# A change to a kernel

A Trainium2 kernel in raw Bass. Each change is traced through the code before it is run; then its result is given, and at the end why.

## The inputs

From the reference program:

~~~python
kernel_name = 'mk_adaln_ffn_d1_seqx_r4_4a0a41'
~~~

The reference program's inputs, by name, type and shape:

~~~text
x: float32 [2, 1024, 256]
cond_1024: float32 [2, 256]
L0_cond_Wx: float32 [256, 256]
L0_cond_Wh: float32 [256, 256]
L0_cond_b: float32 [256]
L0_ffn_gate_w: float32 [8, 256]
L0_ffn_wg: float32 [8, 1024, 256]
L0_ffn_wu: float32 [8, 1024, 256]
L0_ffn_wd: float32 [8, 256, 1024]
~~~

## The kernel

This version passes the check below. Parts that the changes do not touch are left out, as marked.

~~~python
from contextlib import ExitStack
import concourse.bass as bass
from concourse import mybir
F32 = mybir.dt.float32
F16 = mybir.dt.float16
I32 = mybir.dt.int32
ALU = mybir.AluOpType
ACT = mybir.ActivationFunctionType
AX = mybir.AxisListType
P = 128
SCALE = 16.0
NEG = -3.0e38
PAD = 8
TURN_ROWS_AT = (3, 4)
TANH_AT, RANK_AT, X_HI_AT = 12, 14, 22
TICKS = 19
FIRST = 32
START, PERIOD, HALF_T = 208 + FIRST, 24, 12
R = 64
WIDE, WIDE_FIRST = 30, 6
FRONT_AT = range(FIRST + 25, FIRST + 121, 12)
UNITS, FIRST_UNITS, FIRST_STEPS = 14, 24, 6
SILU_AT, HI_AT = (2, 8), (5, 11)
MUL_AT, LO_AT = (4, 10), (6, 0)
YT_AT, WEIGH_AT, X_OUT_AT = 12, (15, 18), (21, 22)
Y_TURN_AT, X_TURN_AT = (13, 14), (19, 20)
SLICE_AT, TAKE_AT, SHIFT_AT, PASS_AT = (7, 8, 9, 11), 19, (13, 14), 15
ADD_AT, SCATTER_AT = (16, 22), (0, 3, 6, 9)
EXTRA = 2
LAST_SCATTERS = (-10, -6, -4, -1)
def build(nc, xT, x, h0T, wx, wh, bias, gateT, w_all, tok0, out):
    B, T, D = x.shape
    H = wh.shape[0]
    E = gateT.shape[2]
    KC = H // P
    TOK = B * T
    STEPS = P // B
    N = T + FIRST
    NBLK = -(-N // STEPS)
    WCOL = w_all.shape[2]
    INNER = WCOL // (3 * KC)
    IC = INNER // P
    HC = IC // 2
    GU = KC * 2 * INNER
    QW = HC * R
    CHUNK = 512
    NCH = E * WCOL // CHUNK
    RING = 4
    REGION = TOK + P
    ROWP = H + PAD
    RT = 22
    NPAIR = (N - START) // PERIOD
    DYN = NPAIR + EXTRA
    J = E // 2
    W = 2 * TOK // R + J
    WL = W + 1
    BIG = 1.0e6
    SEEDS = -(-STEPS // 3) * 2 * B
    assert KC == 2 and B == 2 and HC * R * 2 == 512 and (N - START) % PERIOD == 0 and START - FIRST > 2 * NCH
    assert 2 * HC * KC * 3 == 2 * HALF_T * 2 and PERIOD == 2 * HALF_T and STEPS * B == P
    assert FIRST * B == R and N - (NBLK - 1) * STEPS == FIRST
    rows_dram = nc.dram_tensor("expert_rows", (E * REGION, ROWP), F32, kind="Internal").ap()
    rows_by_expert = rows_dram.rearrange("(e s) c -> s e c", e=E)
    w_cols = w_all.rearrange("p e c -> p (e c)")
    def pair_of(n):
        return divmod(n - START, PERIOD)
    def busy_act(n):
        p, o = pair_of(n)
        if p < -1 or (p == -1 and o not in X_OUT_AT):
            return False
        return o % HALF_T in SILU_AT + HI_AT or o in X_OUT_AT + WEIGH_AT + (YT_AT,)
    def rows_at(blk):
        return [tt for tt in range(5, STEPS) if not busy_act(blk * STEPS + tt)][:4]
    def late(blk):
        return max(1, rows_at(blk)[3] + 1 - RANK_AT)
    def first(blk):
        return 0 if blk else FIRST
    def x_hi_at(blk):
        if blk == 0:
            return FIRST + 3
        return [tt for tt in range(X_HI_AT, STEPS) if not busy_act(blk * STEPS + tt)][0]
    def scatter_steps(blk):
        n = blk * STEPS + TICKS + 1 + late(blk)
        if blk == NBLK - 1:
            return [max(n, N + k) for k in LAST_SCATTERS]
        return [m for m in range(n, n + 2 * PERIOD) if (m - START) % PERIOD in SCATTER_AT][:4]
    def count_step(blk):
        return scatter_steps(blk)[0] - 1 if blk == NBLK - 1 else scatter_steps(blk)[3] - 3
    def scattered(groups):
        return 64 * groups - 32 * (groups > 0) - 32 * (groups == NBLK)
    def pieces(blk):
        return (2, 3) if blk == 1 else (0, 1) if blk == NBLK else (0, 1, 2, 3)
    def slice_step(p):
        return START + (p - 1) * PERIOD + SLICE_AT[0]
    def counted(p):
        n = slice_step(p)
        return sum(count_step(blk) < n for blk in range(1, NBLK))
    with ExitStack() as ctx:
        def sb(name, shape, dt):
            return ctx.enter_context(nc.sbuf_tensor(name, shape, dt))
        def ps(name, shape, dt):
            return ctx.enter_context(nc.psum_tensor(name, shape, dt))
        def sem(name):
            return ctx.enter_context(nc.semaphore(name))
        w_hi = sb("w_hi", [P, E, WCOL], F16)
        w_lo = sb("w_lo", [P, E, WCOL], F16)
        w_hi_cols = w_hi[:].rearrange("p e c -> p (e c)")
        w_lo_cols = w_lo[:].rearrange("p e c -> p (e c)")
        ident32 = sb("ident32", [P, P], F32)
        ident16 = sb("ident16", [P, P], F16)
        tri = sb("tri", [P, P], F16)
        all1 = sb("all1", [P, P], F16)
        wh_hi = sb("wh_hi", [P, 2, H], F16)
        wh_lo = sb("wh_lo", [P, 2, H], F16)
        wh_hi_cols = wh_hi[:].rearrange("p k n -> p (k n)")
        early = sb("early", [P, 4 * H + P], F32)
        wx_hi = early[:, 0:H].bitcast(F16).rearrange("p (k n) -> p k n", k=2)
        wx_lo = early[:, H:2 * H].bitcast(F16).rearrange("p (k n) -> p k n", k=2)
        xt = early[:, 2 * H:3 * H].rearrange("p (k n) -> p k n", k=2)
        x_hi = early[:, 3 * H:3 * H + P].bitcast(F16).rearrange("p (k n) -> p k n", k=2)
        x_lo = early[:, 3 * H + P:4 * H].bitcast(F16).rearrange("p (k n) -> p k n", k=2)
        b_sb = sb("b_sb", [P, 2], F32)
        seed_cols = early[:, 4 * H:4 * H + SEEDS]
        seed = seed_cols.rearrange("p (t c b) -> p t c b", c=2, b=B)
        h0 = sb("h0", [P, 2, B], F32)
        hi = sb("hi", [P, 2, 2, P], F16)
        lo = sb("lo", [P, 2, 2, P], F16)
        h32 = sb("h32", [P, 8], F32)
        gate_hi = sb("gate_hi", [P, 2, E], F16)
        gate_lo = sb("gate_lo", [P, 2, E], F16)
        rev = sb("rev", [P, E], F32)
        base = sb("base", [P, E], F32)
        seen = sb("seen", [P, 2, E], F16)
        lg = sb("lg", [P, E], F32)
        lg2 = sb("lg2", [P, E], F32)
        pick = sb("pick", [P, E], F32)
        oh1 = sb("oh1", [P, E], F32)
        oh2 = sb("oh2", [P, E], F32)
        chosen = sb("chosen", [P, E], F16)
        here = sb("here", [P, 2], F32)
        rank = sb("rank", [P, E], F32)
        st = sb("st", [P, 8], F32)
        slot = sb("slot", [R, 2, 2], I32)
        tok = sb("tok", [P, 1], F32)
        rows = sb("rows", [P, 2, ROWP], F32)
        rows16 = rows[:, :, 0:H].bitcast(F16)
        meta = rows[:, :, H:H + 2]
        pad = sb("pad", [P, ROWP], F32)
        trash = sb("trash", [P, 1], F32)
# ... lines 150 to 192 left out
        bank = [ps(f"bank{n}", [P, 512], F32) for n in range(8)]
        xw = bank[0:3]
# ... lines 195 to 215 left out
        s_zh = sem("hi_products_done")
        s_clr = sem("xw_seeded")
# ... lines 218 to 220 left out
        s_pre = sem("preact")
        s_hi = sem("h_hi")
        s_h32 = sem("h_full")
        s_lo = sem("h_lo")
# ... lines 225 to 247 left out
        s_sil = sem("silu_done")
        s_hid = sem("hidden_done")
        s_hhi = sem("hT_hi_done")
        s_hlo = sem("hT_lo_done")
        s_d = sem("down_done")
        s_yt = sem("yT_copied")
        s_yb = sem("y_turned")
        s_y = sem("y_weighed")
        s_scat = sem("y_added")
        s_scat_last = sem("y_added_last")
        block = ctx.enter_context(nc.Block())
        def preact(n):
            blk, t = divmod(n, STEPS)
            c = blk % 2 * P + t // 3 * 2 * B
            return xw[n % 3][:, c:c + 2 * B]
        def fixed(v):
            return isinstance(v, int)
        def wide(p):
            return fixed(p) and p < WIDE
        def expert(p, half):
            return (p + WIDE_FIRST) % E if wide(p) else 2 * (p % (E // 2)) + half
        def parts(p):
            return p if wide(p) else 2 * p - WIDE
        LISTED, ENDS = 13, 10
        def end_of(eng, j):
            return eng.value_load(ends[0:1, j:j + 1], min_val=1 + j, max_val=W) + DYN
        def end_of_all(eng):
            eng.wait_ge(s_ls, ENDS)
            return end_of(eng, J - 1)
        def split_of(blk, tt):
            n = blk * STEPS + tt - 4 - FIRST
            return n if 0 <= n < 2 * NCH else None
        def half_stage(n):
            return stage[:, n // 2 % RING, (n % 2) * CHUNK // 2:(n % 2 + 1) * CHUNK // 2]
        @block.sync
        def _(sp):
# ... lines 284 to 289 left out
            def load_x(blk):
                sp.wait_ge(s_xlo, blk)
                sp.dma_start(xt, xT[:, :, blk * P:(blk + 1) * P]).then_inc(s_x, 16)
            def load_chunk(c):
                if c >= RING:
                    sp.wait_ge(s_cl, 2 * (c - RING + 1))
                sp.dma_start(stage[:, c % RING], w_cols[:, c * CHUNK:(c + 1) * CHUNK]).then_inc(s_st[c % RING], 16)
            def load_pair(p, groups):
                sp.wait_ge(s_sc, scattered(groups))
                sp.wait_ge(s_row, p + 1 if fixed(p) else set_count)
                if not fixed(p) or p > 0:
                    sp.wait_ge(s_xtp, 2 * p if fixed(p) else turned_count)
                    sp.wait_ge(s_tk, 3 * p if fixed(p) else taken_count)
                for half in range(2):
                    row = sp.value_load(row_now[0:1, half:half + 1], min_val=0, max_val=E * REGION - R)
                    sp.dma_start(xrow[half * R:(half + 1) * R, :], rows_dram[bass.ds(row, R), :]).then_inc(s_xrow, 16)
            sp.wait_ge(s_prep, 5)
            for c in range(RING):
# ... lines 308 to 311 left out
            for n in range(FIRST, N):
# ... lines 313 to 320 left out
                if n == START + 1:
                    sp.dma_start(out[0:TOK, :], x.rearrange("b t d -> (b t) d")).then_inc(s_acc, 16)
                    sp.dma_start(out[TOK:TOK + P, :], pad[:, 0:H]).then_inc(s_acc, 16)
                if tt == max(X_HI_AT, first(blk)) + 8 and blk + 2 < NBLK:
                    load_x(blk + 2)
                if o == SLICE_AT[1] and p >= -1:
# ... lines 327 to 329 left out
            for p in range(NPAIR + 1, DYN):
                load_pair(p, NBLK - 1)
            load_pair(DYN, NBLK)
            end = end_of_all(sp)
            set_count = sp.alloc_register("set_count")
# ... lines 335 to 339 left out
            with sp.Fori(DYN + 1, end + 1) as p:
                load_pair(p, NBLK)
                sp.reg_add(set_count, set_count, 1)
                sp.reg_add(turned_count, turned_count, 2)
# ... lines 344 to 346 left out
        def _(pe):
            def xw_mm(blk, r, n):
                m, k = n // 6, n // 3 % 2
                w, xpart = ((wx_hi, x_hi), (wx_hi, x_lo), (wx_lo, x_hi))[n % 3]
                t0 = (r - blk * STEPS) % 3
                steps = len(range(t0, STEPS, 3))
                c = blk % 2 * P
                dst = xw[r][:, c:c + P].rearrange("p (t c b) -> p t c b", c=2, b=B)[:, 0:steps, m, :]
                mv = xpart[:, k, :].rearrange("p (t b) -> p t b", b=B)[:, t0:STEPS:3, :]
                return pe.matmul(dst, w[:, k, m * P:(m + 1) * P], mv, start=False, stop=False, skip_group_check=True)
            def next_xw(blk, tt):
                each = 1 if blk else 2
                n = tt - x_hi_at(blk) - 2
                if n == 0:
                    pe.wait_ge(s_xlo, blk + 2)
                if 0 <= n < 36 // each:
                    for k in range(each):
                        mm = xw_mm(blk + 1, (blk * STEPS + tt + 2) % 3, n // 3 * each + k)
                    if n == 36 // each - 1:
                        mm.then_inc(s_xw, 1)
                    return each
                return 0
            def hi_products(n):
                blk, tt = divmod(n - 1, STEPS)
                pe.wait_ge(s_hi, n - FIRST + 1)
                for w in (wh_hi, wh_lo):
                    for m in range(2):
                        for k in range(2):
                            mm = pe.matmul(preact(n)[:, B * m:B * m + B], w[:, k, m * P:(m + 1) * P],
                                           hi[:, blk % 2, k, B * tt:B * tt + B], start=False, stop=False,
                                           skip_group_check=True)
                mm.then_inc(s_zh, 1)
            def logits(i, g):
                if g > 0:
                    pe.wait_ge(s_cnt, g)
                else:
                    pe.wait_ge(s_prep, 5)
                n = 0
                for k in range(2):
                    for hp, gp in ((hi, gate_hi), (hi, gate_lo), (lo, gate_hi)):
                        mm = pe.matmul(p_lg, hp[:, i, k, :], gp[:, k, :], start=(n == 0), stop=(n == 5))
                        n += 1
                mm.then_inc(s_lg, 1)
            def turn_rows(i, g, part):
                pe.wait_ge(s_rt, g * RT + 1)
                src = lo if part else hi
                for k in range(2):
                    c = part * H + k * P
                    mm = pe.transpose(p_rows[:, c:c + P], src[:, i, k, :], ident16[:])
                mm.then_inc(s_tr, 1)
            def ranks(i, g):
                pe.wait_ge(s_rows, g * 4 + 4)
                pe.wait_ge(s_rt, g * RT + 13)
                pe.matmul(p_rank, tri[:], chosen[:], start=True, stop=False)
                pe.matmul(p_rank, all1[:], seen[:, i, :], start=False, stop=True)
                pe.matmul(p_cnt, all1[:], seen[:, 1 - i, :], start=False, stop=True,
                          skip_group_check=True).then_inc(s_rk, 1)
            def route(i, g, tt):
                blk = g + 1
                if tt == 0:
                    logits(i, g)
                    return 6
                if tt in TURN_ROWS_AT:
                    turn_rows(i, g, TURN_ROWS_AT.index(tt))
                    return 4
                if tt == RANK_AT + late(blk):
                    ranks(i, g)
                    return 3
                return 0
            def turn_x(p, part):
                if part == 0:
                    pe.wait_ge(s_xrow, 32 * (p + 1))
                    if not fixed(p) or p > 1:
                        pe.wait_ge(s_y, parts(p - 1))
                for c in range(KC * part, KC * part + KC):
                    mm = pe.transpose(p_x[:, c * P:(c + 1) * P], xrow16[:, c * P:(c + 1) * P], ident16[:])
                mm.then_inc(s_xtp, 1)
            def turn_y(p, m):
                if m == 0:
                    pe.wait_ge(s_yt, p + 1)
                    pe.wait_ge(s_xt, 2 * p + 4)
                mm = pe.transpose(p_y[:, m * P:(m + 1) * P], yT[:, m * P:(m + 1) * P], ident32[:])
                if m == 1:
                    mm.then_inc(s_yb, 1)
            def gate_up(p, half, e, up, g, n0, n1):
                q = 2 * p + half
# ... lines 433 to 449 left out
                if n1 == each * 3 * KC:
                    mm.then_inc(s_u if up else s_g, 1)
            def down(p, half, e, g, n0, n1):
                q = 2 * p + half
# ... lines 454 to 461 left out
                for n in range(n0, n1):
# ... lines 463 to 466 left out
                    mm = pe.matmul(p_yT[:, a:a + cols], w[:, e, col:col + P],
                                   part[half][:, g * QW + c * cols:g * QW + (c + 1) * cols], start=(opens and n == 0),
                                   stop=(closes and n % 6 == 5 and c == each - 1), skip_group_check=True)
                if n1 == each * 6:
                    mm.then_inc(s_d, 1)
            def keep_warm(dst, n):
                while n > 0:
                    pe.matmul(dst[:, 0:min(n, 4) * R], wh_hi[:, 0, 0:P], wh_hi_cols[:, 0:min(n, 4) * R],
                              start=False, stop=True, skip_group_check=True)
                    n -= 4
            def heavy(n):
                return pair_of(n)[1] in Y_TURN_AT + X_TURN_AT or (n >= STEPS and n % STEPS in (0,) + TURN_ROWS_AT)
            def tile(p, o, n):
                half, w = divmod(o, HALF_T)
                part, sub = divmod(w, 2)
                fewer = HALF_T + 2 * (heavy(n ^ 1) - heavy(n))
                n0, n1 = (2 * HALF_T - fewer, 2 * HALF_T) if sub else (0, fewer)
                pq, hq = (p, 0) if half else (p - 1, 1)
                t = pq if part in (2, 5) else p
                if t < 0:
                    return 0
                if wide(t):
                    m0, m1 = n0 // 2, n1 // 2
                else:
                    m0, m1 = n0, n1
                if part in (2, 5):
                    down(pq, hq, expert(pq, hq), part // 3, m0, m1)
                else:
                    gate_up(p, half, expert(p, half), int(part in (1, 4)), part // 3, m0, m1)
                return n1 - n0
            def free_cols(o):
                part = o % HALF_T // 2
                if part in (2, 5):
                    return p_yT[:, 2 * P:4 * P]
                dst = p_u if part in (1, 4) else p_g
                return dst[:, 0:QW] if part // 3 else dst[:, QW:2 * QW]
            def step(blk, i, tt):
                n = blk * STEPS + tt
                p, o = pair_of(n)
                last = blk == NBLK - 1
                pi, pt = (i, tt - 1) if tt else (1 - i, STEPS - 1)
                if not last and tt - first(blk) in (2, 3, 4):
                    pe.wait_ge(s_clr, 3 * blk + tt - first(blk) + 2)
                if n + 1 < N:
                    hi_products(n + 1)
                else:
                    pe.wait_ge(s_hi, T + 1)
                pe.wait_ge(s_lo, n - FIRST + 1)
                for m in range(2):
                    for k in range(2):
                        mm = pe.matmul(preact(n)[:, B * m:B * m + B], wh_hi[:, k, m * P:(m + 1) * P],
                                       lo[:, pi, k, B * pt:B * pt + B], start=False, stop=False, skip_group_check=True)
                mm.then_inc(s_pre, 1)
                units = 0
                if p >= 0:
                    units += tile(p, o, n)
                if not last:
                    units += next_xw(blk, tt)
                if blk:
                    units += route(1 - i, blk - 1, tt)
                if p >= 1 and o in Y_TURN_AT:
                    turn_y(p - 1, Y_TURN_AT.index(o))
                    units += 4
                if p >= -1 and o in X_TURN_AT:
                    turn_x(p + 1, X_TURN_AT.index(o))
                    units += 4
                if p >= 0:
                    keep_warm(free_cols(o), (FIRST_UNITS if n < START + FIRST_STEPS else UNITS) - units)
            pe.wait_ge(s_c, 1)
            for r in range(3):
                mm = pe.matmul(xw[r][:, 0:2 * P].rearrange("p (a c) -> p a c", a=2), all1[:],
                               all1[:].unsqueeze(1).to_broadcast([P, 2, P]), start=True, stop=True,
                               skip_group_check=True)
            mm.then_inc(s_bits, 1)
            for n in range(15):
                pe.matmul(bank[(3, 4, 6)[n % 3]][:].rearrange("p (a c) -> p a c", a=4), all1[:],
                          all1[:].unsqueeze(1).to_broadcast([P, 4, P]), start=True, stop=True, skip_group_check=True)
            pe.wait_ge(s_whi, 1)
            pe.wait_ge(s_prep, 2)
            pe.wait_ge(s_xlo, 1)
            pe.wait_ge(s_clr, 3)
            for r in range(3):
                for n in range(12):
                    mm = xw_mm(0, r, n)
            mm.then_inc(s_xw, 1)
            pe.wait_ge(s_whi, 2)
            pe.wait_ge(s_prep, 3)
            pe.wait_ge(s_cp, 5)
            hi_products(FIRST)
            for n in range(FIRST, N):
                step(n // STEPS, n // STEPS % 2, n % STEPS)
            ALL = HC * 6
            def finish_pair(p, e):
                for g in range(2):
                    down(p, 1, e, g, 0, ALL)
            def both(p, half, e, g):
                for up in range(2):
                    gate_up(p, half, e, up, g, 0, ALL)
            def whole_pair(p, j, between=None):
                ea, eb = 2 * j, 2 * j + 1
                both(p, 0, ea, 0)
                for m in range(2):
                    turn_y(p - 1, m)
                both(p, 0, ea, 1)
                both(p, 1, eb, 0)
                if between is not None:
                    between()
                both(p, 1, eb, 1)
# ... lines 575 to 578 left out
                finish_pair(p, eb)
            g = NBLK - 1
            pe.wait_ge(s_hi, T + 1)
            pe.wait_ge(s_lo, T + 1)
            logits(g % 2, g)
            finish_pair(NPAIR - 1, expert(NPAIR - 1, 1))
# ... lines 585 to 587 left out
            ends_of = [pe.alloc_register(f"end_of_loop{j}") for j in range(J - 1)]
            to = []
            def load_ends():
                pe.wait_ge(s_ls, ENDS)
                three = pe.value_load(ends2[0:1, 1:2], min_val=1, max_val=(W << 16) + (W << 8) + W)
                last = end_of(pe, J - 1)
                for j, reg in enumerate(ends_of):
                    if j:
                        pe.reg_alu(reg, three, 8 * j, ALU.logical_shift_right)
                        pe.reg_alu(reg, reg, 255, ALU.bitwise_and)
                    else:
                        pe.reg_alu(reg, three, 255, ALU.bitwise_and)
                    to.append(pe.snap(reg, donate=True, min_val=1 + j, max_val=W) + DYN)
                to.append(last)
# ... lines 602 to 610 left out
        def _(act):
            def copy_rows(g, n):
                act.wait_ge(s_tr, g * 2 + 2)
                if n == 0 and g > 0:
                    act.wait_ge(s_sc, scattered(g))
                cols = slice((n % 2) * H, (n % 2 + 1) * H)
                act.copy(rows16[:, n // 2, cols], p_rows[:, cols]).then_inc(s_rows, 1)
            def tanh_weight(g):
                act.wait_ge(s_rt, g * RT + 10)
                act.activation(st[:, 6:7], st[:, 5:6], ACT.Tanh, scale=0.5 / SCALE).then_inc(s_tanh, 1)
            def x_out(p, part):
                act.wait_ge(s_xtp, 2 * p + 2)
                if not fixed(p):
                    act.wait_ge(s_u, 4 * p)
                elif p > 1:
                    act.wait_ge(s_u, 4 * p - 4)
                xs = x_Tb if fixed(p) and p < DYN and p % 2 else x_Ta
                act.copy(xs[:, KC * part:KC * (part + 1), :].rearrange("p c t -> p (c t)"),
                         p_x[:, KC * part * P:KC * (part + 1) * P]).then_inc(s_xt, 1)
            def silu(p, half, g):
                q = 2 * p + half
                act.wait_ge(s_g, 2 * q + g + 1)
                if not fixed(q) or q:
                    act.wait_ge(s_hlo, 2 * q + g - 1)
                act.activation(hid[:, g * QW:(g + 1) * QW], p_g[:, g * QW:(g + 1) * QW],
                               ACT.Silu, scale=1 / SCALE).then_inc(s_sil, 1)
            def hidden_hi(p, half, g):
                q = 2 * p + half
                act.wait_ge(s_hid, 2 * q + g + 1)
                if not fixed(q) or q > 1:
                    act.wait_ge(s_d, 2 * q + g - 3)
                act.copy(hT_hi[half][:, g * QW:(g + 1) * QW], hid[:, g * QW:(g + 1) * QW]).then_inc(s_hhi, 1)
            def copy_yT(p):
                act.wait_ge(s_d, 4 * p + 4)
                if not fixed(p) or p:
                    act.wait_ge(s_yb, p)
                act.copy(yT, p_yT[:, 0:2 * P]).then_inc(s_yt, 1)
            def weigh(p, half):
                if half == 0:
                    act.wait_ge(s_yb, p + 1)
                    act.wait_ge(s_yb, p + 1)
                act.wait_ge(s_mt, 2 * parts(p) + 2 * half + 2)
                part = slice(0, P) if wide(p) else slice(half * R, (half + 1) * R)
                act.activation(y_sb[part, :], p_y[part, :], ACT.Copy,
                               scale=weight_now[part, 0:1]).then_inc(s_y, 1)
            def split(n):
                c, cols = n // 2, slice(n * CHUNK // 2, (n + 1) * CHUNK // 2)
                act.wait_ge(s_st[c % RING], 16 * (c // RING + 1))
                act.activation(w_hi_cols[:, cols], half_stage(n), ACT.Copy, scale=SCALE).then_inc(s_ch, 1)
            def hi_of(n):
                blk, tt = divmod(n, STEPS)
                act.wait_ge(s_zh, n - FIRST + 1)
                src = preact(n).rearrange("p (c b) -> p c b", c=2)
                act.activation(hi[:, blk % 2, :, B * tt:B * tt + B], src, ACT.Tanh, scale=1 / SCALE).then_inc(s_hi, 1)
            def step(blk, i, tt):
                n = blk * STEPS + tt
                p, o = pair_of(n)
                if n + 1 < N:
                    hi_of(n + 1)
                act.wait_ge(s_pre, n - FIRST + 1)
                act.activation(h32[:, 4 * (tt % 2):4 * (tt % 2) + 4], preact(n), ACT.Tanh,
                               scale=1 / SCALE).then_inc(s_h32, 1)
                if p >= 0:
                    half, w = divmod(o, HALF_T)
                    if p == 0 and o == SILU_AT[0]:
                        act.wait_ge(s_cl, 2 * NCH)
                    if w in SILU_AT:
                        silu(p, half, SILU_AT.index(w))
                    if w in HI_AT:
                        hidden_hi(p, half, HI_AT.index(w))
                    if p >= 1 and o == YT_AT:
                        copy_yT(p - 1)
                    if p >= 1 and o in WEIGH_AT and (o == WEIGH_AT[0] or not wide(p - 1)):
                        weigh(p - 1, WEIGH_AT.index(o))
                if p >= -1 and o in X_OUT_AT:
                    x_out(p + 1, X_OUT_AT.index(o))
                if blk:
                    if tt in rows_at(blk):
                        copy_rows(blk - 1, rows_at(blk).index(tt))
                    if tt == TANH_AT:
                        tanh_weight(blk - 1)
                if blk < NBLK - 1 and tt == x_hi_at(blk):
                    act.wait_ge(s_x, 16 * (blk + 2))
                    act.wait_ge(s_xw, blk + 1)
                    act.copy(x_hi, xt).then_inc(s_xhi, 1)
                if split_of(blk, tt) is not None:
                    split(split_of(blk, tt))
            act.dma_start(wh_sb, wh.rearrange("(k p) n -> p k n", p=P)).then_inc(s_wh, 16)
            act.wait_ge(s_c, 1)
            act.activation(st[:, 7:8], all1[:, 0:1], ACT.Silu)
            act.wait_ge(s_wx, 32)
            act.activation(wx_hi, wx_sb, ACT.Copy, scale=SCALE).then_inc(s_whi, 1)
            act.wait_ge(s_x, 16)
            act.copy(x_hi, xt).then_inc(s_xhi, 1)
            act.wait_ge(s_wh, 16)
            act.activation(wh_hi[:], wh_sb, ACT.Copy, scale=SCALE).then_inc(s_whi, 1)
            act.wait_ge(s_h0, 16)
            act.copy(hi[:, 0, :, R - B:R], h0[:]).then_inc(s_hi, 1)
            hi_of(FIRST)
            for n in range(FIRST, N):
                step(n // STEPS, n // STEPS % 2, n % STEPS)
            def nothing(n):
                pass
            def whole_pair(p, between=nothing):
                silu(p, 0, 0)
                between(0)
                hidden_hi(p, 0, 0)
                silu(p, 0, 1)
                between(1)
                weigh(p - 1, 0)
                hidden_hi(p, 0, 1)
                silu(p, 1, 0)
                weigh(p - 1, 1)
                between(2)
# ... lines 725 to 729 left out
                copy_yT(p)
            g = NBLK - 1
            def rows_and_weight(n):
                if n < 2:
                    copy_rows(g, 2 * n)
                    copy_rows(g, 2 * n + 1)
                else:
                    tanh_weight(g)
# ... lines 738 to 747 left out
        def _(v):
            def present(g):
                return here[:, 0:1] if g == 0 else here[:, 1:2] if g == NBLK - 1 else None
            def route(i, g, tick):
                def done(k):
                    v.wait_ge(s_rt, g * RT + k)
                def op(o):
                    o.then_inc(s_rt, 1)
# ... lines 756 to 825 left out
            def count(g):
                v.wait_ge(s_rk, g + 1)
                v.tensor_tensor(have[:], p_cnt, base[:], ALU.add).then_inc(s_cnt, 1)
            def make_slice(p, k, es=None):
                if es is None:
                    es = slice(expert(p, 0), expert(p, 1) + 1)
# ... lines 832 to 834 left out
                if k == 0:
# ... lines 836 to 839 left out
                    if fixed(p):
                        v.wait_ge(s_cnt, NBLK if p == DYN else NBLK - 1 if p > NPAIR else counted(p))
                    v.scalar_tensor_tensor(out=upto2[:], in0=begin, scalar=float(P if wide(p) else R), in1=limit,
                                           op0=ALU.add, op1=ALU.min).then_inc(s_sl, 1)
                elif k == 1:
                    v.wait_ge(s_sl, 5 * p + 1)
                    if wide(p):
                        v.tensor_tensor(row_now[:], upto2[0:1, :], row_off[:], ALU.add).then_inc(s_row, 1)
                    else:
                        v.tensor_scalar(row_now[:], upto2[0:1, :], -float(R), None, ALU.add).then_inc(s_row, 1)
                    v.tensor_tensor(pos2[:], upto2[:], in_wide[:] if wide(p) else in_half[:], ALU.add).then_inc(s_sl, 1)
                elif k == 2:
                    v.wait_ge(s_sl, 5 * p + 2)
                    v.tensor_tensor(val2[:], pos2[:], begin, ALU.is_ge).then_inc(s_sl, 1)
                else:
                    v.wait_ge(s_sl, 5 * p + 3)
                    v.tensor_reduce(valid[:], val2[:], AX.X, ALU.add).then_inc(s_sl, 1)
                    v.tensor_copy(taken[:, es], upto2[:, 0:1] if wide(p) else upto2[:]).then_inc(s_sl, 1)
            def whole_slice(p, es=None):
                for k in range(4):
                    make_slice(p, k, es)
            def listed_slice(p):
                j = v.value_load(which[0:1, bass.ds(p - DYN, 1)], min_val=0, max_val=J - 1)
                whole_slice(p, bass.ds(j * 2, 2))
            def make_list(k):
                e3 = early[:, 0:J * J].rearrange("p (i j) -> p i j", i=J)
                if k == 0:
                    v.wait_ge(s_cnt, NBLK)
                    v.wait_ge(s_sl, 5 * DYN)
                    o = v.scalar_tensor_tensor(out=need[:], in0=have[:], scalar=float(R - 1), in1=taken[:],
# ... lines 870 to 900 left out
            def times_up(p, half, g):
                q = 2 * p + half
                v.wait_ge(s_sil, 2 * q + g + 1)
                v.wait_ge(s_u, 2 * q + g + 1)
                part = hid[:, g * QW:(g + 1) * QW]
                v.scalar_tensor_tensor(out=part, in0=p_u[:, g * QW:(g + 1) * QW], scalar=1 / SCALE, in1=part,
                                       op0=ALU.mult, op1=ALU.mult).then_inc(s_hid, 1)
            def hidden_lo(p, half, g):
                q = 2 * p + half
                v.wait_ge(s_hhi, 2 * q + g + 1)
                cols = slice(g * QW, (g + 1) * QW)
                v.tensor_tensor(hT_lo[half][:, cols], hid[:, cols], hT_hi[half][:, cols],
                                ALU.subtract).then_inc(s_hlo, 1)
            def take(p):
                v.wait_ge(s_xrow, 32 * (p + 1))
                v.tensor_scalar(off_row[:], xrow[:, H:H + 1], trash[:, 0:1], None, ALU.subtract).then_inc(s_tk, 1)
                if not fixed(p) or p:
                    v.wait_ge(s_mv, p)
                v.tensor_copy(meta_in[:, 1:2], xrow[:, H + 1:H + 2]).then_inc(s_tk, 1)
                v.wait_ge(s_tk, 3 * p + 1)
                v.wait_ge(s_sl, 5 * p + 4)
                v.scalar_tensor_tensor(out=meta_in[:, 0:1], in0=off_row[:], scalar=valid[:, 0:1], in1=trash[:],
                                       op0=ALU.mult, op1=ALU.add).then_inc(s_tk, 1)
            def pass_on(p):
                v.wait_ge(s_tk, 3 * p + 3)
                if not fixed(p) or p:
                    v.wait_ge(s_mt, 2 * parts(p))
                v.tensor_copy(meta_mid[:], meta_in[:]).then_inc(s_mv, 1)
# ... lines 929 to 941 left out
            def split(n):
                v.wait_ge(s_ch, n + 1)
                cols = slice(n * CHUNK // 2, (n + 1) * CHUNK // 2)
                v.scalar_tensor_tensor(out=w_lo_cols[:, cols], in0=half_stage(n), scalar=SCALE,
                                       in1=w_hi_cols[:, cols], op0=ALU.mult, op1=ALU.subtract).then_inc(s_cl, 1)
            def tile(p, o):
                half, w = divmod(o, HALF_T)
                if p >= 0 and w in MUL_AT:
                    times_up(p, half, MUL_AT.index(w))
                if p >= 0 and w == LO_AT[0]:
                    hidden_lo(p, half, 0)
                if w == LO_AT[1] and (p > 0 or (p == 0 and half)):
                    hidden_lo(p if half else p - 1, 1 - half, 1)
                if o in SLICE_AT:
                    make_slice(p + 1, SLICE_AT.index(o))
                if p >= 1 and o in SHIFT_AT and (o == SHIFT_AT[0] or not wide(p - 1)):
                    shift(p - 1, SHIFT_AT.index(o))
                if p >= 0 and o == PASS_AT:
                    pass_on(p)
                if o == TAKE_AT:
                    take(p + 1)
            def step(blk, i, tt):
                n = blk * STEPS + tt
                p, o = pair_of(n)
                last = blk == NBLK - 1
                v.wait_ge(s_h32, n - FIRST + 1)
                v.tensor_tensor(lo[:, i, :, B * tt:B * tt + B],
                                h32[:, 4 * (tt % 2):4 * (tt % 2) + 4].rearrange("p (c b) -> p c b", c=2),
                                hi[:, i, :, B * tt:B * tt + B], ALU.subtract).then_inc(s_lo, 1)
                if tt - first(blk) < 3 and not last:
                    v.tensor_copy(xw[n % 3][:, (1 - i) * P:(1 - i) * P + SEEDS], seed_cols).then_inc(s_clr, 1)
                if not last and tt == x_hi_at(blk) + 1:
                    v.wait_ge(s_xhi, blk + 2)
                    v.tensor_tensor(x_lo, xt, x_hi, ALU.subtract).then_inc(s_xlo, 1)
                if tt and split_of(blk, tt - 1) is not None:
                    split(split_of(blk, tt - 1))
                if tt == 0 and blk and split_of(blk - 1, STEPS - 1) is not None:
                    split(split_of(blk - 1, STEPS - 1))
                if p >= -1:
                    tile(p, o)
                if blk:
                    tick = tt if tt < RANK_AT else tt - late(blk)
                    if tt < RANK_AT or tick >= RANK_AT:
                        route(1 - i, blk - 1, tick)
                    if n == count_step(blk):
                        count(blk - 1)
                if n >= N - 4:
                    make_slice(NPAIR + 1, n - (N - 4))
            v.memset(all1[:], 1.0).then_inc(s_c, 1)
            v.memset(seen[:], 0.0).then_inc(s_c, 1)
            v.memset(rows[:, :, H:], 0.0)
            for half in range(2):
                v.memset(here[half * R:(half + 1) * R, 1 - half:2 - half], 1.0)
# ... lines 995 to 997 left out
            v.wait_ge(s_wx, 32)
            v.tensor_scalar(seed, b_sb[:].unsqueeze(1).unsqueeze(3).to_broadcast([P, SEEDS // (2 * B), 2, B]),
                            SCALE, None, ALU.mult).then_inc(s_prep, 1)
            v.wait_ge(s_prep, 1)
            v.wait_ge(s_bits, 1)
            for r in range(3):
                v.tensor_copy(xw[r][:, 0:SEEDS], seed_cols).then_inc(s_clr, 1)
            v.wait_ge(s_whi, 1)
            v.scalar_tensor_tensor(out=wx_lo, in0=wx_sb, scalar=SCALE, in1=wx_hi,
                                   op0=ALU.mult, op1=ALU.subtract).then_inc(s_prep, 1)
            v.wait_ge(s_xhi, 1)
            v.tensor_tensor(x_lo, xt, x_hi, ALU.subtract).then_inc(s_xlo, 1)
            v.wait_ge(s_whi, 2)
            v.scalar_tensor_tensor(out=wh_lo[:], in0=wh_sb, scalar=SCALE, in1=wh_hi[:],
                                   op0=ALU.mult, op1=ALU.subtract).then_inc(s_prep, 1)
            v.wait_ge(s_hi, 1)
            v.tensor_tensor(lo[:, 0, :, R - B:R], h0[:], hi[:, 0, :, R - B:R], ALU.subtract).then_inc(s_lo, 1)
            v.wait_ge(s_gate, 32)
            v.tensor_scalar(gate_hi[:], gate_sb, SCALE, None, ALU.mult).then_inc(s_prep, 1)
            v.wait_ge(s_prep, 4)
            v.scalar_tensor_tensor(out=gate_lo[:], in0=gate_sb, scalar=SCALE, in1=gate_hi[:],
# ... lines 1019 to 1021 left out
            v.tensor_copy(in_half[0:R, 0:1], hrow[0:R, 0:1]).then_inc(s_c, 1)
            v.tensor_scalar(in_wide[0:R, 0:1], hrow[0:R, 0:1], -float(R), None, ALU.add).then_inc(s_c, 1)
            v.tensor_scalar(in_wide[R:P, 1:2], hrow[R:P, 0:1], -float(R), None, ALU.add).then_inc(s_c, 1)
            v.tensor_scalar(in_half[R:P, 1:2], hrow[R:P, 0:1], -float(R), None, ALU.add).then_inc(s_c, 1)
            v.tensor_copy(taken[:], base[:]).then_inc(s_c, 1)
            v.wait_ge(s_c, 7)
            for n in range(FIRST, N):
                step(n // STEPS, n // STEPS % 2, n % STEPS)
            def nothing(n):
                pass
# ... lines 1032 to 1051 left out
            def lists(k0, k1):
                for k in range(k0, k1):
                    make_list(k)
# ... lines 1055 to 1059 left out
            def count_and_place(n):
                if n == 5:
                    count(g)
                    for tick in (15, 16, 17):
                        route(g % 2, g, tick)
                if n == 6:
                    route(g % 2, g, 18)
                    route(g % 2, g, 19)
                    lists(0, 1)
                    whole_slice(DYN, slice(0, 2))
            def list_pairs(n):
                if n >= 1:
                    lists((1, 2, 3, 4, 5, 9)[n - 1], (2, 3, 4, 5, 9, LISTED)[n - 1])
# ... lines 1073 to 1082 left out
        def _(pool):
            def iota(out, pattern, base_, mult=0):
                return pool.iota(out, pattern, base=base_, channel_multiplier=mult,
                                 allow_small_or_imprecise_dtypes=True)
# ... lines 1087 to 1107 left out
            iota(hcol[:], [[1, WL]], 0).then_inc(s_padc, 1)
            def scatter_rows(blk, n, at=None):
                half, k = divmod(n, 2)
                if at is not None:
                    pool.wait_ge(s_hi, at - FIRST + 1)
                pool.wait_ge(s_rt, RT * blk)
                pool.indirect_dma_start(rows_dram, bass.IndirectOffsetOnAxis(ap=slot[:, half, k:k + 1], axis=0),
                                        rows[half * R:(half + 1) * R, k, :], None).then_inc(s_sc, 16)
            def add_half(p, half, weighed, added, s=s_scat):
                pool.wait_ge(s_acc, 32)
                pool.wait_ge(s_y, weighed)
                pool.wait_ge(s_scat, added)
                part = slice(half * R, (half + 1) * R)
                pool.indirect_dma_start(out, bass.IndirectOffsetOnAxis(ap=place_now[:, half:half + 1], axis=0),
                                        y_sb[part, :], None, compute_op=ALU.add).then_inc(s, 16)
            def add_static(p, half):
                if not wide(p):
                    add_half(p, half, parts(p) + half + 1, 16 * parts(p) + 16 * half)
                elif half == 0:
                    pool.wait_ge(s_acc, 32)
                    pool.wait_ge(s_y, parts(p) + 1)
                    pool.wait_ge(s_scat, 16 * parts(p))
                    pool.indirect_dma_start(out, bass.IndirectOffsetOnAxis(ap=place_wide[:, 0:1], axis=0),
                                            y_sb[:], None, compute_op=ALU.add).then_inc(s_scat, 16)
            for n in range(FIRST, N):
                blk, tt = divmod(n, STEPS)
# ... lines 1134 to 1159 left out
def kernel(x, cond_1024, L0_cond_Wx, L0_cond_Wh, L0_cond_b, L0_ffn_gate_w, L0_ffn_wg, L0_ffn_wu, L0_ffn_wd):
# ... lines 1161 to 1168 left out
    def chunks(m):
        return np.ascontiguousarray(m.reshape(kc, P, *m.shape[1:]).swapaxes(0, 1))
# ... lines 1171 to 1186 left out
    args = [nc.dram_tensor(k, v.shape, mybir.dt.from_np(v.dtype), kind="ExternalInput").ap() for k, v in arrays.items()]
    out = nc.dram_tensor("out", (b * t + P, d), F32, kind="ExternalOutput").ap()
# ... lines 1189 to 1192 left out
~~~

## The check

Each version is built for the chip and then run in the instruction-level simulator with its race detector on. The run must end, and the outputs must be finite and agree with the reference within bounds. A version can fail by a data race, a semaphore race, a deadlock, NaN or inf, wrong values, a read of memory that it has not written, or a refusal by the build. The simulator fills memory that was never written with NaN and refuses most reads of bytes that still belong to an earlier tile.

## Change 1, to the kernel above

~~~diff
--- before.py
+++ after.py
@@ -12,7 +12,8 @@
 NEG = -3.0e38
 PAD = 8
 TURN_ROWS_AT = (3, 4)
-TANH_AT, RANK_AT, X_HI_AT = 12, 14, 22
+TANH_AT, RANK_AT, X_HI_AT = 12, 14, 16
+LEAD = 3
 TICKS = 19
 FIRST = 32
 START, PERIOD, HALF_T = 208 + FIRST, 24, 12
@@ -78,7 +79,10 @@
     def x_hi_at(blk):
         if blk == 0:
             return FIRST + 3
-        return [tt for tt in range(X_HI_AT, STEPS) if not busy_act(blk * STEPS + tt)][0]
+        copies = rows_at(blk)
+        at = [tt for tt in range(X_HI_AT, STEPS) if tt not in copies and not busy_act(blk * STEPS + tt)][0]
+        assert at + 2 + 36 <= STEPS - LEAD
+        return at
     def scatter_steps(blk):
         n = blk * STEPS + TICKS + 1 + late(blk)
         if blk == NBLK - 1:
@@ -123,8 +127,8 @@
         seed_cols = early[:, 4 * H:4 * H + SEEDS]
         seed = seed_cols.rearrange("p (t c b) -> p t c b", c=2, b=B)
         h0 = sb("h0", [P, 2, B], F32)
-        hi = sb("hi", [P, 2, 2, P], F16)
-        lo = sb("lo", [P, 2, 2, P], F16)
+        state = sb("state", [P, 2, 2, 2, P], F16)
+        lo, hi = state[:, 0], state[:, 1]
         h32 = sb("h32", [P, 8], F32)
         gate_hi = sb("gate_hi", [P, 2, E], F16)
         gate_lo = sb("gate_lo", [P, 2, E], F16)
@@ -260,6 +264,20 @@
             blk, t = divmod(n, STEPS)
             c = blk % 2 * P + t // 3 * 2 * B
             return xw[n % 3][:, c:c + 2 * B]
+        def state_at(n):
+            blk, t = divmod(n, STEPS)
+            return blk % 2, B * t
+        def h32_at(n):
+            return h32[:, 2 * B * (n % 2):2 * B * (n % 2 + 1)]
+        def seeds(n):
+            blk, t = divmod(n, STEPS)
+            return blk < NBLK - 1 and t - first(blk) < 3
+        def two(first, second):
+            step = second.offset - first.offset
+            if step < 0:
+                return None
+            rows, cols = first.ap
+            return bass.AP(first.tensor, first.offset, [list(rows), [step, 2], list(cols)])
         def fixed(v):
             return isinstance(v, int)
         def wide(p):
@@ -359,6 +377,7 @@
                 n = tt - x_hi_at(blk) - 2
                 if n == 0:
                     pe.wait_ge(s_xlo, blk + 2)
+                    pe.wait_ge(s_clr, 3 * blk + 6)
                 if 0 <= n < 36 // each:
                     for k in range(each):
                         mm = xw_mm(blk + 1, (blk * STEPS + tt + 2) % 3, n // 3 * each + k)
@@ -366,16 +385,43 @@
                         mm.then_inc(s_xw, 1)
                     return each
                 return 0
-            def hi_products(n):
-                blk, tt = divmod(n - 1, STEPS)
-                pe.wait_ge(s_hi, n - FIRST + 1)
-                for w in (wh_hi, wh_lo):
+            def product(out, w, m, k, moving):
+                return pe.matmul(out, w[:, k, m * P:(m + 1) * P], moving, start=False, stop=False,
+                                 skip_group_check=True)
+            def before(n, m):
+                return preact(n)[:, B * m:B * m + B]
+            def col(part, n, k):
+                i, c = state_at(n)
+                return part[:, i, k, c:c + B]
+            def ahead(n, ws):
+                for w in ws:
                     for m in range(2):
                         for k in range(2):
-                            mm = pe.matmul(preact(n)[:, B * m:B * m + B], w[:, k, m * P:(m + 1) * P],
-                                           hi[:, blk % 2, k, B * tt:B * tt + B], start=False, stop=False,
-                                           skip_group_check=True)
+                            mm = product(before(n, m), w, m, k, col(hi, n - 1, k))
                 mm.then_inc(s_zh, 1)
+            def state_products(n):
+                leads = n + LEAD < N
+                if leads:
+                    pe.wait_ge(s_hi, n + LEAD - FIRST + 1)
+                pe.wait_ge(s_lo, n - FIRST + 1)
+                for m in range(2):
+                    for k in range(2):
+                        mv = two(col(lo, n - 1, k), col(hi, n + LEAD - 1, k)) if leads else None
+                        to = two(before(n, m), before(n + LEAD, m)) if leads else None
+                        if leads and to is None:
+                            product(before(n + LEAD, m), wh_hi, m, k, col(hi, n + LEAD - 1, k))
+                        if to is None:
+                            mm = product(before(n, m), wh_hi, m, k, col(lo, n - 1, k))
+                        else:
+                            mm = product(to, wh_hi, m, k, mv)
+                mm.then_inc(s_pre, 1)
+            def low_weights(n):
+                pe.wait_ge(s_hi, n - FIRST + 1)
+                for m in range(2):
+                    for k in range(2):
+                        mm = product(before(n, m), wh_lo, m, k, col(hi, n - 1, k))
+                if seeds(n - 2):
+                    mm.then_inc(s_zh, 1)
             def logits(i, g):
                 if g > 0:
                     pe.wait_ge(s_cnt, g)
@@ -504,19 +550,9 @@
                 n = blk * STEPS + tt
                 p, o = pair_of(n)
                 last = blk == NBLK - 1
-                pi, pt = (i, tt - 1) if tt else (1 - i, STEPS - 1)
-                if not last and tt - first(blk) in (2, 3, 4):
-                    pe.wait_ge(s_clr, 3 * blk + tt - first(blk) + 2)
-                if n + 1 < N:
-                    hi_products(n + 1)
-                else:
-                    pe.wait_ge(s_hi, T + 1)
-                pe.wait_ge(s_lo, n - FIRST + 1)
-                for m in range(2):
-                    for k in range(2):
-                        mm = pe.matmul(preact(n)[:, B * m:B * m + B], wh_hi[:, k, m * P:(m + 1) * P],
-                                       lo[:, pi, k, B * pt:B * pt + B], start=False, stop=False, skip_group_check=True)
-                mm.then_inc(s_pre, 1)
+                state_products(n)
+                if n + 2 < N:
+                    low_weights(n + 2)
                 units = 0
                 if p >= 0:
                     units += tile(p, o, n)
@@ -552,7 +588,9 @@
             pe.wait_ge(s_whi, 2)
             pe.wait_ge(s_prep, 3)
             pe.wait_ge(s_cp, 5)
-            hi_products(FIRST)
+            for n in range(FIRST, FIRST + LEAD):
+                pe.wait_ge(s_hi, n - FIRST + 1)
+                ahead(n, (wh_hi, wh_lo) if n < FIRST + 2 else (wh_hi,))
             for n in range(FIRST, N):
                 step(n // STEPS, n // STEPS % 2, n % STEPS)
             ALL = HC * 6
@@ -658,18 +696,16 @@
                 act.wait_ge(s_st[c % RING], 16 * (c // RING + 1))
                 act.activation(w_hi_cols[:, cols], half_stage(n), ACT.Copy, scale=SCALE).then_inc(s_ch, 1)
             def hi_of(n):
-                blk, tt = divmod(n, STEPS)
-                act.wait_ge(s_zh, n - FIRST + 1)
+                i, c = state_at(n)
                 src = preact(n).rearrange("p (c b) -> p c b", c=2)
-                act.activation(hi[:, blk % 2, :, B * tt:B * tt + B], src, ACT.Tanh, scale=1 / SCALE).then_inc(s_hi, 1)
+                act.activation(hi[:, i, :, c:c + B], src, ACT.Tanh, scale=1 / SCALE).then_inc(s_hi, 1)
             def step(blk, i, tt):
                 n = blk * STEPS + tt
                 p, o = pair_of(n)
-                if n + 1 < N:
-                    hi_of(n + 1)
                 act.wait_ge(s_pre, n - FIRST + 1)
-                act.activation(h32[:, 4 * (tt % 2):4 * (tt % 2) + 4], preact(n), ACT.Tanh,
-                               scale=1 / SCALE).then_inc(s_h32, 1)
+                act.activation(h32_at(n), preact(n), ACT.Tanh, scale=1 / SCALE).then_inc(s_h32, 1)
+                if n + LEAD < N:
+                    hi_of(n + LEAD)
                 if p >= 0:
                     half, w = divmod(o, HALF_T)
                     if p == 0 and o == SILU_AT[0]:
@@ -706,7 +742,9 @@
             act.activation(wh_hi[:], wh_sb, ACT.Copy, scale=SCALE).then_inc(s_whi, 1)
             act.wait_ge(s_h0, 16)
             act.copy(hi[:, 0, :, R - B:R], h0[:]).then_inc(s_hi, 1)
-            hi_of(FIRST)
+            for n in range(FIRST, FIRST + LEAD):
+                act.wait_ge(s_zh, n - FIRST + 1)
+                hi_of(n)
             for n in range(FIRST, N):
                 step(n // STEPS, n // STEPS % 2, n % STEPS)
             def nothing(n):
@@ -966,10 +1004,11 @@
                 last = blk == NBLK - 1
                 v.wait_ge(s_h32, n - FIRST + 1)
                 v.tensor_tensor(lo[:, i, :, B * tt:B * tt + B],
-                                h32[:, 4 * (tt % 2):4 * (tt % 2) + 4].rearrange("p (c b) -> p c b", c=2),
+                                h32_at(n).rearrange("p (c b) -> p c b", c=2),
                                 hi[:, i, :, B * tt:B * tt + B], ALU.subtract).then_inc(s_lo, 1)
-                if tt - first(blk) < 3 and not last:
-                    v.tensor_copy(xw[n % 3][:, (1 - i) * P:(1 - i) * P + SEEDS], seed_cols).then_inc(s_clr, 1)
+                if seeds(n):
+                    v.wait_ge(s_zh, LEAD + 3 * blk + tt - first(blk) + 1)
+                    v.tensor_copy(xw[(n + 2) % 3][:, (1 - i) * P:(1 - i) * P + SEEDS], seed_cols).then_inc(s_clr, 1)
                 if not last and tt == x_hi_at(blk) + 1:
                     v.wait_ge(s_xhi, blk + 2)
                     v.tensor_tensor(x_lo, xt, x_hi, ALU.subtract).then_inc(s_xlo, 1)
~~~

### Trace

1. Hunks in order.
- X_HI_AT goes 22 to 16; LEAD = 3 is new.
- `x_hi_at` skips the `rows_at` steps and asserts room before STEPS - LEAD.
- `hi` and `lo` become views of one tensor `state`.
- New helpers `state_at`, `h32_at`, `seeds`, `two`.
- `next_xw` gains a wait on s_clr at 3*blk+6.
- PE: `hi_products` is replaced by `ahead`, `state_products` and `low_weights`. These touch xw[0:3], s_hi, s_lo, s_pre and s_zh.
- PE `step`: the s_clr waits and the closing wait for s_hi at T+1 go away.
- PE prologue runs `ahead` three times.
- ACT: `hi_of` loses its s_zh wait and runs three steps ahead, after h32.
- DVE: seeds go to bank (n+2)%3 behind an s_zh wait.

2. Sizes. B=2 and STEPS=64; FIRST*B=64 and N=T+32. `state` takes 2*2*2*128*2 = 2048 bytes per partition, the same as the two old tensors together. `lo` sits at elements 0..511 and `hi` at 512..1023. Space is unchanged.

3. Does the assert in `x_hi_at` hold? It needs at <= 23. The ACT-busy offsets are 2, 5, 8, 11, 12, 14, 15, 17, 18, 20 to 23. The worst phase has tt=5 at offset 12. Free steps are then offsets 13, 16, 19, 0, which are tt 6, 9, 12, 17. tt=16 is offset 23 and busy, 17 is a copy, 18 is offset 1 and free, so at=18. Early blocks give 16. Blocks without a long busy run do no worse, since no free gap exceeds five steps. The assert holds, and `next_xw` ends by tt 60 at the latest while preact of the next block is first used at tt=61.

4. Are the operands of `two` well formed? The moving operand pairs lo(n-1) with hi(n+2). If the parity goes 1 to 0 the step is 512-256 plus or minus columns, still positive. The output pairs preact(n) with preact(n+3), both in xw[n%3] since 3 divides the lead: step 4 inside a block, positive from even to odd, and negative from odd to even. There `to` is None and separate matmuls are issued. Each pair is [row, 128], [step, 2], [1, 2]: partitions come from dim 0, and one bank is written, as the Trainium skill's "PSUM — Partial Sum Buffer" requires of one matmul.

5. First trips. s_hi becomes 1 with the h0 copy. `ahead(32)` waits for 1 and raises s_zh to 1; ACT's `hi_of(32)` makes s_hi 2. The same for 33 and 34 ends with s_zh=3, s_hi=4. PE step 32 waits `n + LEAD - FIRST + 1` = 4 and s_lo >= 1. Both are met. wh_lo products: 32 and 33 get theirs in `ahead`, 34 gets its own from `low_weights(34)` at step 32, and so on. Each step gets exactly one.

6. Middle trip: does `low_weights(n+2)` write preact(n+2) while ACT still reads it in `hi_of(n+2)`? That read runs in ACT step n-1 and brings s_hi to n+2-FIRST+2 = n-FIRST+4. The wait in `low_weights(n+2)` is only n+2-FIRST+1 = n-FIRST+3, one short. However `state_products(n)` precedes it on PE and, when `leads`, waits n+3-FIRST+1 = n-FIRST+4. That wait closes it for every n with n+3 < N. The bank is also quiet: ACT step n reads bank n%3, while `low_weights` and `next_xw` write (n+2)%3.

7. Seeds. At n=32 DVE waits s_zh >= 4, given by `low_weights(34)`, then writes bank 34%3=1. ACT's reads of that bank, h32(n-1) and hi(n+2), precede h32(n), which DVE waited for. PE next touches that bank in `state_products(34)`, after s_lo >= 3, which is lo(33), queued on DVE behind the seed copy; DVE is a strict FIFO. `next_xw` has its own s_clr wait of 3+3*(blk+1), which counts every seed. No cycle: PE's `low_weights(n+2)` needs s_lo only up to lo(n-1), and DVE waits for s_zh after lo(n).

8. Overwriting. hi of block blk+1 starts at tt=61 of blk, over block blk-1; logits and row turns for that block ran on PE at tt 0, 3, 4, before s_pre(n). h32 slot n%2 is rewritten after s_pre(n), which needed lo(n-1). Both closed.

9. x loading. `load_x(blk+2)` now comes at tt=24 and waits s_xlo >= blk+2, so xt is no longer read. ACT's x_hi copy waits s_xw >= blk+1, so x_hi is free.

10. Last trips, with T = N-FIRST. Counts: hi(N-2) brings s_hi to T, and hi(N-1) brings it to T+1. ACT step N-4 issues h32(N-4), then `hi_of(N-1)`, which reads preact(N-1).
PE step N-4: `leads` is true (N-1 < N), and it waits s_hi >= T. `low_weights(N-2)` is safe, its reader being finished.
PE step N-3: `leads = n + LEAD < N` is N < N, false. The s_hi wait is skipped. Only `pe.wait_ge(s_lo, n - FIRST + 1)` remains, which means lo(N-4). Then `n + 2 < N` holds, so `low_weights(N-1)` is issued with wait s_hi >= N-1-FIRST+1 = T. That is hi(N-2), already complete. It then writes preact(N-1) in bank (N-1)%3.

11. Does anything else order `hi_of(N-1)` before that write? lo(N-4) waits on s_h32 of N-4, which ACT raises before `hi_of(N-1)`, not after. ACT's FIFO gives no order in that direction. The s_pre of N-3 goes from PE to ACT. The removed `pe.wait_ge(s_hi, T + 1)` survives only before the final `logits`, after step N-1. PE's remaining work in step N-4 (offset 20) is `gate_up` for up, g=1 and `turn_x` part 1. The latter has no wait. The former's waits are left out; to cover the read they would need an ACT increment issued after `hi_of(N-1)`, such as the silu of that same step, which is not an input of an up product. `ranks` in the last block falls at tt=15, not 28.
So ACT reads preact(N-1) while PE may accumulate into the same bytes, with nothing between. The Trainium skill's "PSUM — Partial Sum Buffer" makes a TensorE write and a ScalarE read of one bank and quadrant at once a collision, so the bank is unsafe as well.

12. Is the remaining tail sound? Step N-2 has no `low_weights`; step N-1 waits lo(N-2), which follows h32(N-2) and therefore hi(N-1) on ACT. Only the one place is open. The hi chain now omits wh_lo, but lo = h32 - hi holds the difference, so values stay close.

13. Weighing. No build refusal, hang or unwritten read shows up. The one fault is the tail write of `low_weights(N-1)` against `hi_of(N-1)`, present on each run as an unordered pair. The expected result is a data race report. The residual doubt is an unseen wait in `gate_up`.

Verdict before the run: it fails with a data race (chance of passing: 13 in 100).

### Result

The version failed with a data race.

~~~text
PsumBankConflict: PSUM bank conflict (core 0): PE WRITE(bank2) and the earlier Activation READ(bank2) both use PSUM bank 2, partitions 0-31, and nothing orders them: the earlier instruction is Activation instruction #2746 and engine PE is only synchronized with Activation instructions through #2745.
Prior Instruction I-27676 : ACT Activation out=[dt.float16@state_set+574:[[1024, 128], [128, 2], [1, 2]]] in=[dt.float32@bank2_set+40:[[512, 128], [1, 4]], 0, 0.0625, 0] func=ActivationFunctionType.Tanh  update:S[h_hi]++1
Current Instruction I-20552 :  PE Matmult wait:S[h_hi]>=1024 out=[dt.float32@bank2_set+40:[[512, 128], [1, 2]]] in=[dt.float16@state_set+572:[[1024, 128], [1, 2]], dt.float16@wh_lo_set:[[512, 128], [1, 128]]] start_tensor_calc=False stop_tensor_calc=False tile_size=(128, 128) tile_position=(0, 0) 
~~~

## Trying a fix

Steps 10 and 11 found it. Activation #2746 is `hi_of(N-1)`: it reads `bank2_set+40` and writes `state_set+574`. The PE Matmult is `low_weights(N-1)` in step N-3; its wait `S[h_hi]>=1024` is T and covers PE only through #2745. It needs T+1.

~~~diff
--- before.py
+++ after.py
@@ -417,5 +417,5 @@
                 mm.then_inc(s_pre, 1)
             def low_weights(n):
-                pe.wait_ge(s_hi, n - FIRST + 1)
+                pe.wait_ge(s_hi, n - FIRST + 2)
                 for m in range(2):
                     for k in range(2):
~~~

`hi_of(n)` raises `s_hi` to n - FIRST + 2, so its read now precedes the write. Earlier steps already wait that long in `state_products`; only step N-3 changes. There `hi_of(N-1)` needs `s_pre` of step N-4, already issued by PE, so no cycle arises, and T+1 is the final total. Left-out tail lines or numerical error could hide a second fault, but the main loop had nearly finished. Chance of passing: 88 in 100.

The patched version passed the check.

The run confirms that one count more orders the tail read before the PE write; the patched version was not run on a chip. The patch cures the fault, keeps the three-step lead and adds order only at step N-3. No other printed place needs mending. One correction: the wait "covers PE only through #2745" is wrong. Count T shows only `hi_of(N-2)`, in ACT step N-5; the h32 of N-4 is reached through s_lo.

## Why change 1 failed

Before the change, `hi_of` waited on s_zh until the hi products were finished, and at the last step PE waited for s_hi at T + 1.

The deciding rule stands in the message and in the Trainium skill's "PSUM — Partial Sum Buffer": TensorE and ScalarE must not use one bank and quadrant at once. The page measures error 1004 and wrong read data, so a run on a chip can end that way when the two overlap.

The trace in hindsight. The trace's forecast was right, and steps 10 and 11 decided it. Step 3 is false in "The worst phase has tt=5 at offset 12" and "at=18": blocks start at offsets 0, 8 or 16, so tt=5 falls at 5, 13 or 21, and the largest value of `x_hi_at` past block 0 is 17. Step 9 is false in "now comes at tt=24" for block 0, where `max(X_HI_AT, first(blk)) + 8` gives 40. Neither changes a conclusion. Step 11 left open the hidden waits of `gate_up`; the message settles that they give no order, and the patched version passed without touching them.

To carry over. When a lookahead guard such as `n + LEAD < N` also guards a wait, check the last steps for other writes, here `low_weights(n + 2)`, that relied on that wait to clear an earlier read of the same bytes or of the same PSUM bank and quadrant.
